# Selecting each batch's LoRA A matrix by label-indexed DMAs from DRAM on the sync queue, in place of a resident table copied by GpSimd

A Trainium2 kernel in raw Bass, reviewed for correctness before it was run.

## The reference

~~~python
import numpy as np
import jax
import jax.numpy as jnp
def _softmax(x, axis=-1):
    return jax.nn.softmax(x, axis=axis)
def _gelu(x):
    return jax.nn.gelu(x, approximate=True)
def _silu(x):
    return jax.nn.silu(x)
def _sigmoid(x):
    return jax.nn.sigmoid(x)
def _layernorm(x, axis=-1, eps=1e-05):
    m = jnp.mean(x, axis=axis, keepdims=True)
    v = jnp.var(x, axis=axis, keepdims=True)
    return (x - m) / jnp.sqrt(v + eps)
def _scatter_add(tgt, idx, src, axis=0):
    return tgt.at[idx].add(src)
def _segment_sum(src, seg, n):
    return jax.ops.segment_sum(src, seg, n)
kernel_name = 'mk_cond_resid_d2_seqx_r8_f5f0dd'
def setup_inputs(seed: int=0):
    np.random.seed(seed)
    _w = jnp.asarray
    def _rec_inputs():
        import jax
        import jax.numpy as jnp
        _rk = jax.random.key(seed)
        x = -7.109e-05 + 0.9999 * jax.random.normal(jax.random.fold_in(_rk, 1), (64, 32, 512), jnp.float32)
        _lenS = 32 - jax.random.randint(jax.random.fold_in(_rk, 7), (64,), 0, max(1, 32 // 4) + 1, jnp.int32)
        _lenS2 = 32 - jax.random.randint(jax.random.fold_in(_rk, 8), (64,), 0, max(1, 32 // 4) + 1, jnp.int32)
        itok_B_0_15 = jax.random.randint(jax.random.fold_in(_rk, 11), (64,), 0, 16, jnp.int32)
        itok_B_0_2 = jax.random.randint(jax.random.fold_in(_rk, 12), (64,), 0, 3, jnp.int32)
        return (x, itok_B_0_15, itok_B_0_2)
    x, itok_B_0_15, itok_B_0_2 = _rec_inputs()
    def _L0_cond_setup():
        import jax, jax.numpy as jnp
        import numpy as np
        NUM_CONDITIONS = 16
        IN_CH = 32
        OUT_CH = 32
        B = 64
        T = 512
        key = jax.random.key(seed)
        k_x, k_w, k_c = jax.random.split(key, 3)
        x = jax.random.normal(k_x, (B, IN_CH, T), dtype=jnp.float32)
        bound = float(np.sqrt(6.0 / IN_CH))
        weights = jax.random.uniform(k_w, (NUM_CONDITIONS, IN_CH, OUT_CH), dtype=jnp.float32, minval=-bound, maxval=bound)
        condition = jax.random.randint(k_c, (B,), 0, NUM_CONDITIONS, dtype=jnp.int64)
        return {'x': x, 'weights': weights, 'condition': condition}
    _L0_cond_all = _L0_cond_setup()
    _L0_cond_in = {k: v for k, v in _L0_cond_all.items() if k in ('weights',)}
    del _L0_cond_all
    def _L1_cond_setup():
        import jax, jax.numpy as jnp
        import numpy as np
        B, S, D_IN, D_OUT = (4, 256, 512, 512)
        R, NUM_LABELERS = (32, 5)
        LORA_SCALING = 16 / 32
        key = jax.random.key(seed)
        k1, k2, k3, k4, k5 = jax.random.split(key, 5)
        x = jax.random.normal(k1, (B, S, D_IN), dtype=jnp.float32)
        labeler_index = jax.random.randint(k2, (B,), 0, NUM_LABELERS, dtype=jnp.int64)
        W = jax.random.normal(k3, (D_OUT, D_IN), dtype=jnp.float32) * 0.02
        lora_A = jax.random.normal(k4, (NUM_LABELERS, D_IN, R), dtype=jnp.float32) * 0.02
        lora_B_w = jax.random.normal(k5, (D_OUT, R), dtype=jnp.float32) * 0.02
        return {'x': x, 'labeler_index': labeler_index, 'W': W, 'lora_A': lora_A, 'lora_B_w': lora_B_w}
    _L1_cond_all = _L1_cond_setup()
    _L1_cond_in = {k: v for k, v in _L1_cond_all.items() if k in ('W', 'lora_A', 'lora_B_w')}
    del _L1_cond_all
    return {'x': x, 'itok_B_0_15': itok_B_0_15, 'itok_B_0_2': itok_B_0_2, 'L0_cond_weights': _L0_cond_in['weights'], 'L1_cond_W': _L1_cond_in['W'], 'L1_cond_lora_A': _L1_cond_in['lora_A'], 'L1_cond_lora_B_w': _L1_cond_in['lora_B_w']}
def reference(x, itok_B_0_15, itok_B_0_2, L0_cond_weights, L1_cond_W, L1_cond_lora_A, L1_cond_lora_B_w):
    import jax
    import jax.numpy as jnp
    def _L0_cond_ref(x, weights, condition):
        import jax, jax.numpy as jnp
        import numpy as np
        NUM_CONDITIONS = 16
        IN_CH = 32
        OUT_CH = 32
        B = 64
        T = 512
        W = weights[condition]
        return jnp.einsum('bct,bcd->bdt', x, W)
    def _L1_cond_ref(x, labeler_index, W, lora_A, lora_B_w):
        import jax, jax.numpy as jnp
        import numpy as np
        B, S, D_IN, D_OUT = (4, 256, 512, 512)
        R, NUM_LABELERS = (32, 5)
        LORA_SCALING = 16 / 32
        base = jnp.einsum('bsi,oi->bso', x, W)
        labelers_A = lora_A[labeler_index]
        low = jnp.einsum('bsi,bir->bsr', x, labelers_A)
        delta = jnp.einsum('bsr,or->bso', low, lora_B_w) * LORA_SCALING
        return base + delta
    x = x + _L0_cond_ref(x, L0_cond_weights, itok_B_0_15)
    x = x + _L1_cond_ref(x, itok_B_0_2, L1_cond_W, L1_cond_lora_A, L1_cond_lora_B_w)
    return x
_drawn_inputs = setup_inputs
def setup_inputs(seed=0):
    import zlib
    import numpy as np
    out = dict(_drawn_inputs(seed))
    spreads = {}
    factors = {}
    for name, (base, spread) in spreads.items():
        noise = np.random.default_rng([zlib.crc32(name.encode()), seed]).standard_normal(out[name].shape)
        drawn = base * np.exp(spread * noise) if base else spread * noise
        out[name] = jnp.asarray(drawn.astype(out[name].dtype))
    for name, factor in factors.items():
        out[name] = (out[name] * factor).astype(out[name].dtype)
    return out
~~~

## The kernel before

This version passed the check below.

~~~python
from contextlib import ExitStack
import concourse.bass as bass
from concourse import mybir
F32 = mybir.dt.float32
F32R = mybir.dt.float32r
I32 = mybir.dt.int32
ALU = mybir.AluOpType
COPY = mybir.ActivationFunctionType.Copy
P = 128
def conditioned_lora_kernel(nc, x, cond, label, W0, W, A, Bw, out):
    B, S, T = x.shape
    NL, _, R = A.shape
    O = W.shape[0]
    BT = P // S
    TILES = B // BT
    PAIRS = TILES // 2
    QUADS = TILES // 4
    QS = 4 * BT
    C = T // P
    OC = O // P
    Q = P // R
    WARM = 6
    H = O // 2
    E = O // 4
    W_ORDER = (1, 0, 3, 2)
    assert S == R == 32 and T == O == 512
    J = T // Q
    assert J == P and C == J // R and C == Q and OC == Q
    x_pair = x.rearrange("(k b) s (q j) -> k q s b j", b=2 * BT, q=Q)
    x_tile = x.rearrange("(k b) s t -> k (b s) t", b=BT)
    A_cols = A.rearrange("l (p c) r -> p l (c r)", c=C)
    Bw_cols = Bw.rearrange("(p o) r -> p (o r)", o=OC)
    out_rows = out.rearrange("(k b) s t -> k s b t", b=BT)
    W0_rows = W0.rearrange("n c d -> (n c) d")
    with ExitStack() as ctx:
        def sb(name, shape, dt=F32):
            return ctx.enter_context(nc.sbuf_tensor(name, shape, dt))
        def ps(name, shape):
            return ctx.enter_context(nc.psum_tensor(name, shape, F32))
        def sem(name):
            return ctx.enter_context(nc.semaphore(name))
        warm = sb("warm", [P, P], F32R)
        ident = sb("ident", [P, P])
        fold_id = sb("fold_id", [P, R])
        p_num = sb("p_num", [P, 1])
        group = sb("group", [P, 1])
        row_of = sb("row_of", [P, 1])
        cond_i = sb("cond_i", [1, B], I32)
        label_i = sb("label_i", [1, B], I32)
        a_at = sb("a_at", [1, B], I32)
        cond_r = sb("cond_r", [1, B], F32R)
        ones_r = sb("ones_r", [1, P], F32R)
        cond_all = sb("cond_all", [P, B])
        w0_row = sb("w0_row", [P, TILES], I32)
        w_sb = sb("w_sb", [P, OC, T])
        a_sb = sb("a_sb", [P, NL * C * R])
        a_sel = sb("a_sel", [P, B, C * R])
        bw_sb = sb("bw_sb", [P, OC, R])
        bw_rep = sb("bw_rep", [P, OC, Q, R])
        b_stack = sb("b_stack", [P, O], F32R)
        m_hi = sb("m_hi", [P, C, O], F32R)
        m_lo = sb("m_lo", [P, C, O], F32R)
        w0_sel = sb("w0_sel", [P, TILES, S])
        x_rows = sb("x_rows", [P, 2, T])
        x_sb = sb("x_sb", [P, 2, 2, BT, J])
        xt = sb("xt", [P, 2, 2, C, P])
        xt_hi = sb("xt_hi", [P, 2, C, 2 * P], F32R)
        xt_lo = sb("xt_lo", [P, 2, C, 2 * P], F32R)
        mix = sb("mix", [P, 4, S])
        u_sb = sb("u_sb", [P, 4, O])
        low_rep = sb("low_rep", [P, 4, Q, R])
        low_stack = sb("low_stack", [P, 4 * P], F32R)
        y_sb = sb("y_sb", [P, QUADS - 1, BT, O])
        y_two = sb("y_two", [P, BT, H])
        y_one = sb("y_one", [P, 2, BT, E])
        p_y = [ps(f"p_y{i}", [P, O]) for i in range(4)]
        p_u = [ps(f"p_u{i}", [P, O]) for i in range(2)]
        p_low = ps("p_low", [P, O])
        p_fold = ps("p_fold", [P, O])
        p_end = [p_u[0], p_u[1], p_low, p_fold]
        s_cond_in = sem("s_cond_in")
        s_label_in = sem("s_label_in")
        s_bw_in = sem("s_bw_in")
        s_a_in = sem("s_a_in")
        s_w_in = [sem(f"s_w_in{i}") for i in range(OC)]
        s_rows_in = [sem(f"s_rows_in{i}") for i in range(2)]
        s_x_in = [sem(f"s_x_in{i}") for i in range(2)]
        s_w0_in = [sem(f"s_w0_in{i}") for i in range(QUADS)]
        s_y_out = sem("s_y_out")
        s_warm = sem("s_warm")
        s_pool = sem("s_pool")
        s_group = sem("s_group")
        s_ones = sem("s_ones")
        s_cond = sem("s_cond")
        s_cond_all = sem("s_cond_all")
        s_cond_sb = sem("s_cond_sb")
        s_row_of = sem("s_row_of")
        s_w0_row = sem("s_w0_row")
        s_a_at = sem("s_a_at")
        s_a_sel = sem("s_a_sel")
        s_diag = sem("s_diag")
        s_diag_right = sem("s_diag_right")
        s_bw_rep = sem("s_bw_rep")
        s_bT = sem("s_bT")
        s_bhi = sem("s_bhi")
        s_blo = sem("s_blo")
        s_m = sem("s_m")
        s_mhi = sem("s_mhi")
        s_mlo = sem("s_mlo")
        s_rows_t = sem("s_rows_t")
        s_rows_xt = sem("s_rows_xt")
        s_xt = sem("s_xt")
        s_xhi = sem("s_xhi")
        s_xlo = sem("s_xlo")
        s_low = sem("s_low")
        s_low_rep = sem("s_low_rep")
        s_fold = sem("s_fold")
        s_stack = sem("s_stack")
        s_stack_lo = sem("s_stack_lo")
        s_u = sem("s_u")
        s_u_even = sem("s_u_even")
        s_u_odd = sem("s_u_odd")
        s_mix = sem("s_mix")
        s_y = sem("s_y")
        s_y_copied = sem("s_y_copied")
        s_two = sem("s_two")
        s_one = sem("s_one")
        s_end_act = sem("s_end_act")
        s_end_dve = sem("s_end_dve")
        left, right = slice(0, H), slice(H, O)
        halves = (left, right)
        blk = ctx.enter_context(nc.Block())
        @blk.sync
        def _(sp):
            def load(p, slot):
                for q in range(Q):
                    sp.dma_start(x_sb[R * q:R * (q + 1), slot].rearrange("s u b j -> s (u b) j"),
                                 x_pair[p, q]).then_inc(s_x_in[slot], 16)
            def store(k):
                sp.wait_ge(s_y_copied, BT * (k + 1))
                for j in range(4):
                    sp.dma_start(out_rows[4 * k + j], y_sb[S * j:S * (j + 1), k]).then_inc(s_y_out, 16)
            def load_next(p):
                sp.wait_ge(s_xt, 2 * (p - 2))
                load(p, p % 2)
            sp.dma_start(x_rows[:, 0], x_tile[0]).then_inc(s_rows_in[0], 16)
            for o in W_ORDER:
                sp.dma_start(w_sb[:, o], W[P * o:P * (o + 1), :]).then_inc(s_w_in[o], 16)
            sp.dma_start(x_rows[:, 1], x_tile[1]).then_inc(s_rows_in[1], 16)
            sp.dma_start(a_sb[:].rearrange("p (l n) -> p l n", l=NL), A_cols).then_inc(s_a_in, 16)
            load(1, 1)
            load(2, 0)
            load_next(3)
            load_next(4)
            load_next(5)
            store(0)
            load_next(6)
            load_next(7)
            store(1)
            store(2)
            sp.wait_ge(s_two, BT)
            for j in range(4):
                sp.dma_start(out_rows[TILES - 4 + j // 2][:, :, halves[j % 2]],
                             y_two[S * j:S * (j + 1)]).then_inc(s_y_out, 16)
            sp.wait_ge(s_one, BT)
            for j in range(4):
                sp.dma_start(out_rows[TILES - 2][:, :, E * j:E * (j + 1)],
                             y_one[S * j:S * (j + 1), 0]).then_inc(s_y_out, 16)
            sp.wait_ge(s_end_act, 2)
            sp.wait_ge(s_end_dve, 2)
            for j in range(2):
                sp.dma_start(out_rows[TILES - 1][:, :, E * j:E * (j + 1)],
                             y_one[S * j:S * (j + 1), 1]).then_inc(s_y_out, 16)
            sp.wait_ge(s_y_out, 16 * (4 * (QUADS - 1) + 12))
        @blk.gpsimd
        def _(pool):
            nc.gpsimd.iota(p_num[:], pattern=[[0, 1]], base=0, channel_multiplier=1,
                           allow_small_or_imprecise_dtypes=True).then_inc(s_pool, 1)
            pool.wait_ge(s_pool, 1)
            nc.gpsimd.memset(ident[:], 0.0).then_inc(s_pool, 1)
            pool.wait_ge(s_pool, 2)
            nc.gpsimd.affine_select(out=ident[:], in_=ident[:], compare_op=ALU.not_equal, fill=1.0, base=0,
                                    pattern=[[-1, P]], channel_multiplier=1).then_inc(s_pool, 1)
            pool.wait_ge(s_pool, 3)
            nc.gpsimd.memset(fold_id[:], 0.0).then_inc(s_pool, 1)
            for j in range(Q):
                pool.wait_ge(s_pool, 4 + j)
                nc.gpsimd.affine_select(out=fold_id[:], in_=fold_id[:], compare_op=ALU.not_equal, fill=1.0,
                                        base=-R * j, pattern=[[-1, R]], channel_multiplier=1).then_inc(s_pool, 1)
            pool.wait_ge(s_cond_in, 16)
            nc.gpsimd.tensor_copy(cond_r[:], cond_i[:]).then_inc(s_cond, 1)
            pool.wait_ge(s_label_in, 16)
            nc.gpsimd.tensor_scalar(label_i[:], label_i[:], 0, NL - 1, ALU.max, ALU.min).then_inc(s_a_at, 1)
            pool.wait_ge(s_a_at, 1)
            nc.gpsimd.tensor_scalar(a_at[:], label_i[:], C * R, None, ALU.mult).then_inc(s_a_at, 1)
            for o in W_ORDER[2:]:
                pool.wait_ge(s_w_in[o], 16)
                w_diag = w_sb[:, o, P * o:P * (o + 1)]
                nc.gpsimd.tensor_tensor(w_diag, w_diag, ident[:], ALU.add).then_inc(s_diag_right, 1)
            def gather(t):
                nc.gpsimd.indirect_dma_start(
                    out=w0_sel[:, t, :], out_offset=None, in_=W0_rows,
                    in_offset=bass.IndirectOffsetOnAxis(ap=w0_row[:, t:t + 1], axis=0),
                ).then_inc(s_w0_in[t // 4], 16)
            def select_a(k):
                first = QS * k
                _, ats = nc.values_load_multi_w_load_instructions(
                    a_at[0:1, first:first + QS], engines=(mybir.EngineType.Pool,), min_val=0,
                    max_val=(NL - 1) * C * R,
                    skip_runtime_bounds_check_because="the label was clamped to 0..NL-1 on the chip")
                for i in range(QS):
                    nc.gpsimd.tensor_copy(a_sel[:, first + i], a_sb[:, bass.ds(ats[i], C * R)]).then_inc(s_a_sel, 1)
            def mix_of(k):
                pool.wait_ge(s_w0_in[k], 64)
                if k:
                    pool.wait_ge(s_y, k)
                nc.gpsimd.tensor_tensor(mix[:], w0_sel[:, 4 * k:4 * k + 4],
                                        fold_id[:].unsqueeze(1).broadcast_to([P, 4, S]), ALU.add).then_inc(s_mix, 1)
            pool.wait_ge(s_a_at, 2)
            pool.wait_ge(s_a_in, 16)
            select_a(0)
            pool.wait_ge(s_group, BT)
            pool.wait_ge(s_row_of, 1)
            pool.wait_ge(s_cond_sb, 1)
            cond_v = cond_all[:].rearrange("p (k b) -> p b k", b=BT)
            for j in range(BT):
                quarter = slice(R * j, R * (j + 1))
                if j:
                    pool.wait_ge(s_w0_row, j)
                nc.gpsimd.tensor_scalar(w0_row[quarter], cond_v[quarter, j], float(S), row_of[quarter, 0:1],
                                        ALU.mult, ALU.add).then_inc(s_w0_row, 1)
            pool.wait_ge(s_w0_row, BT)
            for t in range(4):
                gather(t)
            mix_of(0)
            for k in range(1, QUADS):
                select_a(k)
                for t in range(4 * k, 4 * k + 4):
                    gather(t)
                mix_of(k)
        @blk.scalar
        def _(act):
            act.dma_start(cond_i[:], cond.unsqueeze(0)).then_inc(s_cond_in, 16)
            act.dma_start(label_i[:], label.unsqueeze(0)).then_inc(s_label_in, 16)
            act.dma_start(bw_sb[:].rearrange("p o r -> p (o r)"), Bw_cols).then_inc(s_bw_in, 16)
            def split_rows(u, bank):
                act.wait_ge(s_rows_t, u + 1)
                nc.scalar.activation(xt_hi[:, 0, :, P * u:P * (u + 1)],
                                     bank[:].rearrange("p (c r) -> p c r", c=C), COPY).then_inc(s_xhi, 1)
            def split_x(t):
                slot, u = t // 2 % 2, t % 2
                act.wait_ge(s_xt, t - 1)
                if t >= 4:
                    act.wait_ge(s_u, 2 * (t // 2) - 2)
                nc.scalar.activation(xt_hi[:, slot, :, P * u:P * (u + 1)], xt[:, slot, u], COPY).then_inc(s_xhi, 1)
            def copy_u(t, bank):
                act.wait_ge(s_u, t + 1)
                nc.scalar.activation(u_sb[:, t % 4], bank[:], COPY).then_inc(s_u_even, 1)
            def copy_y(k, i):
                act.wait_ge(s_y, k + 1)
                nc.scalar.activation(y_sb[:, k, i], p_y[i][:], COPY).then_inc(s_y_copied, 1)
            def split_m(half, b):
                act.wait_ge(s_m, 2 * half + b + 1)
                nc.scalar.activation(m_hi[:, 2 * b:2 * b + 2, halves[half]],
                                     p_y[2 * half + b][:].rearrange("p (c o) -> p c o", c=2), COPY).then_inc(s_mhi, 1)
            def stack_low(k):
                act.wait_ge(s_fold, k + 1)
                nc.scalar.activation(low_stack[:], p_fold[:], COPY).then_inc(s_stack, 1)
            split_rows(0, p_low)
            act.wait_ge(s_bw_in, 16)
            nc.scalar.activation(bw_rep[:], bw_sb[:].unsqueeze(2).broadcast_to([P, OC, Q, R]), COPY).then_inc(s_bw_rep, 1)
            split_m(0, 0)
            split_m(0, 1)
            split_rows(1, p_fold)
            split_m(1, 0)
            split_m(1, 1)
            act.wait_ge(s_bT, 1)
            nc.scalar.activation(b_stack[:].rearrange("q (p o) -> q p o", o=OC),
                                 p_y[0][:].rearrange("q (o p) -> q p o", o=OC), COPY, scale=0.5).then_inc(s_bhi, 1)
            split_x(2)
            split_x(3)
            stack_low(0)
            copy_u(0, p_u[0])
            split_x(4)
            split_x(5)
            copy_u(2, p_y[2])
            for k in range(1, QUADS):
                split_x(4 * k + 2)
                split_x(4 * k + 3)
                stack_low(k)
                copy_y(k - 1, 0)
                copy_y(k - 1, 1)
                copy_u(4 * k, p_u[0])
                copy_y(k - 1, 2)
                copy_y(k - 1, 3)
                if k < QUADS - 1:
                    split_x(4 * k + 4)
                    split_x(4 * k + 5)
                copy_u(4 * k + 2, p_u[0])
            for i in range(BT):
                act.wait_ge(s_y, QUADS)
                nc.scalar.activation(y_two[:, i], p_y[i][:, 0:H], COPY).then_inc(s_two, 1)
            for i in range(BT):
                act.wait_ge(s_y, QUADS + 1)
                nc.scalar.activation(y_one[:, 0, i], p_y[i][:, 0:E], COPY).then_inc(s_one, 1)
            for i in range(2):
                act.wait_ge(s_y, QUADS + 2)
                nc.scalar.activation(y_one[:, 1, i], p_u[i][:, 0:E], COPY).then_inc(s_end_act, 1)
            act.wait_ge(s_end_act, 2)
            act.wait_ge(s_end_dve, 2)
            for j in range(2, 4):
                act.dma_start(out_rows[TILES - 1][:, :, E * j:E * (j + 1)],
                              y_one[S * j:S * (j + 1), 1]).then_inc(s_y_out, 16)
        @blk.vector
        def _(dve):
            def transpose_x(t):
                p, u = t // 2, t % 2
                slot = p % 2
                if u == 0:
                    dve.wait_ge(s_x_in[slot], 16 * Q * ((p + 1) // 2))
                    if p >= 3:
                        dve.wait_ge(s_xlo, 2 * p - 2)
                        dve.wait_ge(s_low, (p - 2) // 2 + 1)
                if p == 2:
                    dve.wait_ge(s_low, 1)
                    dve.wait_ge(s_rows_xt, 2)
                nc.vector.transpose(xt[:, slot, u].rearrange("p c (b s) -> p c b s", s=S),
                                    x_sb[:, slot, u].rearrange("p b (i c) -> p c b i", c=C)).then_inc(s_xt, 1)
            def split_rows(u, bank):
                dve.wait_ge(s_xhi, u + 1)
                cols = slice(P * u, P * (u + 1))
                nc.vector.tensor_tensor(xt_lo[:, 0, :, cols], bank[:].rearrange("p (c r) -> p c r", c=C),
                                        xt_hi[:, 0, :, cols].bitcast(F32), ALU.subtract).then_inc(s_xlo, 1)
            def keep_rows(u, bank):
                nc.vector.tensor_copy(xt[:, 0, u], bank[:].rearrange("p (c r) -> p c r", c=C)).then_inc(s_rows_xt, 1)
            def split_x(t):
                slot, u = t // 2 % 2, t % 2
                dve.wait_ge(s_xhi, t + 1)
                cols = slice(P * u, P * (u + 1))
                nc.vector.tensor_tensor(xt_lo[:, slot, :, cols], xt[:, slot, u], xt_hi[:, slot, :, cols].bitcast(F32),
                                        ALU.subtract).then_inc(s_xlo, 1)
            def copy_u(t, bank, cols=slice(0, O), part=0):
                dve.wait_ge(s_u, t + 1 + part)
                nc.vector.tensor_copy(u_sb[:, t % 4, cols], bank[:, cols]).then_inc(s_u_odd, 1)
            def copy_low(k):
                dve.wait_ge(s_low, k + 1)
                nc.vector.tensor_copy(low_rep[:], p_low[:, 0:P].rearrange("p (u r) -> p u r", u=4).unsqueeze(2)
                                      .broadcast_to([P, 4, Q, R])).then_inc(s_low_rep, 1)
            def rest_of_low(k):
                dve.wait_ge(s_stack, k + 1)
                nc.vector.tensor_tensor(low_stack[2 * R:P], p_fold[2 * R:P], low_stack[2 * R:P].bitcast(F32),
                                        ALU.subtract).then_inc(s_stack_lo, 1)
            def diag_w(k):
                o = W_ORDER[k]
                dve.wait_ge(s_w_in[o], 16)
                w_diag = w_sb[:, o, P * o:P * (o + 1)]
                nc.vector.tensor_tensor(w_diag, w_diag, ident[:], ALU.add).then_inc(s_diag, 1)
            def split_m(half, b):
                dve.wait_ge(s_mhi, 2 * half + b + 1)
                two, cols = slice(2 * b, 2 * b + 2), halves[half]
                nc.vector.tensor_tensor(m_lo[:, two, cols], p_y[2 * half + b][:].rearrange("p (c o) -> p c o", c=2),
                                        m_hi[:, two, cols].bitcast(F32), ALU.subtract).then_inc(s_mlo, 1)
            nc.vector.memset(warm[:].bitcast(F32), 1.0).then_inc(s_warm, 1)
            for j in range(BT):
                nc.vector.memset(group[R * j:R * (j + 1)], float(j)).then_inc(s_group, 1)
            dve.wait_ge(s_group, BT)
            dve.wait_ge(s_pool, 1)
            nc.vector.scalar_tensor_tensor(row_of[:], group[:], -float(R), p_num[:], ALU.mult,
                                           ALU.add).then_inc(s_row_of, 1)
            dve.wait_ge(s_warm, 1)
            nc.vector.tensor_copy(ones_r[:], warm[0:1, :].bitcast(F32)).then_inc(s_ones, 1)
            dve.wait_ge(s_pool, 3)
            diag_w(0)
            diag_w(1)
            split_rows(0, p_low)
            dve.wait_ge(s_cond_all, 1)
            nc.vector.tensor_copy(cond_all[:], p_fold[:, 0:B]).then_inc(s_cond_sb, 1)
            split_m(0, 0)
            split_m(0, 1)
            split_rows(1, p_fold)
            split_m(1, 0)
            split_m(1, 1)
            keep_rows(0, p_low)
            keep_rows(1, p_fold)
            transpose_x(2)
            transpose_x(3)
            dve.wait_ge(s_bhi, 1)
            for j in (1, 3):
                at = slice(R * j, R * (j + 1))
                nc.vector.scalar_tensor_tensor(b_stack[at].rearrange("q (p o) -> q p o", o=OC),
                                               p_y[0][at].rearrange("q (o p) -> q p o", o=OC), 0.5,
                                               b_stack[at].bitcast(F32).rearrange("q (p o) -> q p o", o=OC),
                                               ALU.mult, ALU.subtract).then_inc(s_blo, 1)
            split_x(2)
            copy_low(0)
            split_x(3)
            transpose_x(4)
            rest_of_low(0)
            transpose_x(5)
            copy_u(1, p_u[1])
            split_x(4)
            split_x(5)
            transpose_x(6)
            transpose_x(7)
            copy_u(3, p_y[3])
            for k in range(1, QUADS):
                t = 4 * k
                more = k < QUADS - 1
                copy_low(k)
                if more:
                    transpose_x(t + 4)
                rest_of_low(k)
                split_x(t + 2)
                split_x(t + 3)
                if more:
                    transpose_x(t + 5)
                copy_u(t + 1, p_u[1])
                if more:
                    split_x(t + 4)
                    split_x(t + 5)
                    transpose_x(t + 6)
                    transpose_x(t + 7)
                    copy_u(t + 3, p_u[1])
            copy_u(TILES - 1, p_u[1], left)
            copy_u(TILES - 1, p_low, right, part=1)
            for i in range(2, BT):
                dve.wait_ge(s_y, QUADS + 2)
                nc.vector.tensor_copy(y_one[:, 1, i], p_end[i][:, 0:E]).then_inc(s_end_dve, 1)
        @blk.tensor
        def _(pe):
            mm = nc.tensor.matmul
            def low_quad(k):
                pe.wait_ge(s_a_sel, QS * (k + 1))
                for u in range(4):
                    for c in range(C):
                        for b in range(BT):
                            last = mm(p_low[S * b:S * (b + 1), R * u:R * (u + 1)],
                                      xt[:, u // 2, u % 2, c, S * b:S * (b + 1)],
                                      a_sel[:, QS * k + BT * u + b, R * c:R * (c + 1)],
                                      start=(c == 0), stop=(c == C - 1))
                last.then_inc(s_low, 1)
            def spread_low(k):
                pe.wait_ge(s_low_rep, k + 1)
                for u in range(4):
                    last = mm(p_fold[:, P * u:P * (u + 1)], low_rep[:, u], ident[:],
                              start=(u == 0), stop=(u == 3), is_transpose=True)
                last.then_inc(s_fold, 1)
            def main_tile(bank, slot, u, cols=slice(0, O), half=None, chunks=range(C)):
                to = bank[:, cols]
                rows = slice(P * u, P * (u + 1))
                for c in chunks:
                    if half is not None:
                        pe.wait_ge(s_mlo, 2 * half + c // 2 + 1)
                    mm(to, xt_hi[:, slot, c, rows], m_hi[:, c, cols], start=(c == 0 and half != 1), stop=False)
                    mm(to, xt_hi[:, slot, c, rows], m_lo[:, c, cols], start=False, stop=False)
                    mm(to, xt_lo[:, slot, c, rows], m_hi[:, c, cols], start=False, stop=False)
            def delta_tile(bank, u, cols=slice(0, O)):
                mm(bank[:, cols], low_stack[:, P * u:P * (u + 1)], b_stack[:, cols],
                   start=False, stop=True).then_inc(s_u, 1)
            def mix_product(to, cols, i, j, tile, at):
                return mm(to[S * j:S * (j + 1), cols], mix[S * i:S * (i + 1), tile], u_sb[S * i:S * (i + 1), tile, at],
                          start=True, stop=True)
            def mix_quad():
                for i in range(BT):
                    for j in range(4):
                        last = mix_product(p_y[i], slice(0, O), i, j, j, slice(0, O))
                last.then_inc(s_y, 1)
            def mix_two():
                for i in range(BT):
                    for j in range(4):
                        last = mix_product(p_y[i], left, i, j, j // 2, halves[j % 2])
                last.then_inc(s_y, 1)
            def mix_one(banks, tile):
                for i in range(BT):
                    for j in range(4):
                        last = mix_product(banks[i], slice(0, E), i, j, tile, slice(E * j, E * (j + 1)))
                last.then_inc(s_y, 1)
            def transpose_w(k):
                half, o = k // 2, W_ORDER[k]
                rows_t = w_sb[:, o].rearrange("p (t c) -> p c t", c=C)
                for c in range(C):
                    at = H * (c % 2) + P * (o % 2)
                    last = mm(p_y[2 * half + c // 2][:, at:at + P], rows_t[:, c], ident[:],
                              start=(k % 2 == 0 and c % 2 == 0), stop=(k % 2 == 1 and c % 2 == 1), is_transpose=True)
                    if k % 2 == 1 and c % 2 == 1:
                        last.then_inc(s_m, 1)
            def transpose_rows(u, bank):
                pe.wait_ge(s_rows_in[u], 16)
                rows_t = x_rows[:, u].rearrange("p (t c) -> p c t", c=C)
                for c in range(C):
                    last = mm(bank[:, P * c:P * (c + 1)], rows_t[:, c], ident[:], start=(c == 0), stop=(c == C - 1),
                              is_transpose=True)
                last.then_inc(s_rows_t, 1)
            def transpose_b(bank):
                pe.wait_ge(s_bw_rep, 1)
                for o in range(OC):
                    last = mm(bank[:, P * o:P * (o + 1)], bw_rep[:, o], ident[:],
                              start=(o == 0), stop=(o == OC - 1), is_transpose=True)
                last.then_inc(s_bT, 1)
            pe.wait_ge(s_warm, 1)
            for i in range(WARM):
                mm(p_low[:], warm[:], warm[:].unsqueeze(1).broadcast_to([P, 4, P]), start=True, stop=True)
            pe.wait_ge(s_pool, 3)
            transpose_rows(0, p_low)
            pe.wait_ge(s_cond, 1)
            pe.wait_ge(s_ones, 1)
            mm(p_fold[:, 0:B], ones_r[:], cond_r[:], start=True, stop=True).then_inc(s_cond_all, 1)
            pe.wait_ge(s_diag, 1)
            transpose_w(0)
            pe.wait_ge(s_diag, 2)
            transpose_w(1)
            pe.wait_ge(s_diag_right, 1)
            transpose_w(2)
            pe.wait_ge(s_diag_right, 2)
            transpose_w(3)
            pe.wait_ge(s_cond_sb, 1)
            transpose_rows(1, p_fold)
            pe.wait_ge(s_xlo, 1)
            main_tile(p_u[0], 0, 0, left, half=0)
            transpose_b(p_y[0])
            pe.wait_ge(s_xlo, 2)
            main_tile(p_u[1], 0, 1, left, half=0)
            main_tile(p_u[0], 0, 0, right, half=1)
            main_tile(p_u[1], 0, 1, right, half=1)
            pe.wait_ge(s_rows_xt, 2)
            pe.wait_ge(s_xt, 2)
            low_quad(0)
            pe.wait_ge(s_xlo, 3)
            main_tile(p_y[2], 1, 0, chunks=(0, 1))
            spread_low(0)
            main_tile(p_y[2], 1, 0, chunks=(2, 3))
            pe.wait_ge(s_bhi, 1)
            pe.wait_ge(s_blo, 2)
            pe.wait_ge(s_stack_lo, 1)
            delta_tile(p_u[0], 0)
            delta_tile(p_u[1], 1)
            delta_tile(p_y[2], 2)
            pe.wait_ge(s_xlo, 4)
            main_tile(p_y[3], 1, 1)
            delta_tile(p_y[3], 3)
            def begin_quad(k):
                pe.wait_ge(s_xt, 4 * k + 2)
                low_quad(k)
                pe.wait_ge(s_u_even, 2 * k)
                pe.wait_ge(s_u_odd, 2 * k)
                pe.wait_ge(s_mix, k)
                if k > 1:
                    pe.wait_ge(s_y_copied, BT * (k - 1))
                mix_quad()
                spread_low(k)
                pe.wait_ge(s_xlo, 4 * k + 1)
                main_tile(p_u[0], 0, 0)
                pe.wait_ge(s_stack_lo, k + 1)
                delta_tile(p_u[0], 0)
                pe.wait_ge(s_xlo, 4 * k + 2)
                main_tile(p_u[1], 0, 1)
                delta_tile(p_u[1], 1)
                pe.wait_ge(s_u_even, 2 * k + 1)
                pe.wait_ge(s_xlo, 4 * k + 3)
                main_tile(p_u[0], 1, 0)
                delta_tile(p_u[0], 2)
                pe.wait_ge(s_u_odd, 2 * k + 1)
                pe.wait_ge(s_xlo, 4 * k + 4)
            for k in range(1, QUADS - 1):
                begin_quad(k)
                main_tile(p_u[1], 1, 1)
                delta_tile(p_u[1], 3)
            begin_quad(QUADS - 1)
            pe.wait_ge(s_mix, QUADS)
            pe.wait_ge(s_y_copied, BT * (QUADS - 1))
            mix_two()
            main_tile(p_u[1], 1, 1, left)
            delta_tile(p_u[1], 3, left)
            main_tile(p_low, 1, 1, right)
            delta_tile(p_low, 3, right)
            pe.wait_ge(s_u_even, TILES // 2)
            pe.wait_ge(s_two, BT)
            mix_one(p_y, 2)
            pe.wait_ge(s_u_odd, TILES // 2 + 1)
            mix_one(p_end, 3)
_INS = ["x", "itok_B_0_15", "itok_B_0_2", "L0_cond_weights", "L1_cond_W", "L1_cond_lora_A", "L1_cond_lora_B_w"]
def kernel(**inputs):
    import numpy as np
    import concourse.bacc as bacc
    from concourse.bass_utils import run_bass_kernel_spmd
    nc = bacc.Bacc("TRN2", target_bir_lowering=False, num_devices=1)
    arrays, args = {}, []
    for name in _INS:
        a = np.ascontiguousarray(inputs[name])
        arrays[f"in_{name}"] = a
        args.append(nc.dram_tensor(f"in_{name}", a.shape, mybir.dt.from_np(a.dtype), kind="ExternalInput").ap())
    shape = inputs["x"].shape
    out = nc.dram_tensor("out_0", shape, F32, kind="ExternalOutput").ap()
    conditioned_lora_kernel(nc, *args, out)
    r = run_bass_kernel_spmd(nc, [arrays], core_ids=[0])
    return r.results[0]["out_0"]
~~~

## The change

The change drops the resident table `a_sb` and the 64 GpSimd copies that picked each batch's A matrix out of it. The sync engine now loads the clamped labels into registers, sixteen at a time, and issues one DMA per batch from `A_rows[label]` straight into `a_sel`. These loads are interleaved with the x loads and output stores, quad by quad. Per quad, GpSimd is left with the W0 gathers and the mix additions, and TensorE waits on `s_a_sel` in DMA units of 16.

~~~diff
--- before.py
+++ after.py
@@ -27,9 +27,9 @@
     J = T // Q
     assert J == P and C == J // R and C == Q and OC == Q
     x_pair = x.rearrange("(k b) s (q j) -> k q s b j", b=2 * BT, q=Q)
     x_tile = x.rearrange("(k b) s t -> k (b s) t", b=BT)
-    A_cols = A.rearrange("l (p c) r -> p l (c r)", c=C)
+    A_rows = A.rearrange("l (p c) r -> l p (c r)", c=C)
     Bw_cols = Bw.rearrange("(p o) r -> p (o r)", o=OC)
     out_rows = out.rearrange("(k b) s t -> k s b t", b=BT)
     W0_rows = W0.rearrange("n c d -> (n c) d")
     with ExitStack() as ctx:
@@ -46,15 +46,13 @@
         group = sb("group", [P, 1])
         row_of = sb("row_of", [P, 1])
         cond_i = sb("cond_i", [1, B], I32)
         label_i = sb("label_i", [1, B], I32)
-        a_at = sb("a_at", [1, B], I32)
         cond_r = sb("cond_r", [1, B], F32R)
         ones_r = sb("ones_r", [1, P], F32R)
         cond_all = sb("cond_all", [P, B])
         w0_row = sb("w0_row", [P, TILES], I32)
         w_sb = sb("w_sb", [P, OC, T])
-        a_sb = sb("a_sb", [P, NL * C * R])
         a_sel = sb("a_sel", [P, B, C * R])
         bw_sb = sb("bw_sb", [P, OC, R])
         bw_rep = sb("bw_rep", [P, OC, Q, R])
         b_stack = sb("b_stack", [P, O], F32R)
@@ -80,9 +78,8 @@
         p_end = [p_u[0], p_u[1], p_low, p_fold]
         s_cond_in = sem("s_cond_in")
         s_label_in = sem("s_label_in")
         s_bw_in = sem("s_bw_in")
-        s_a_in = sem("s_a_in")
         s_w_in = [sem(f"s_w_in{i}") for i in range(OC)]
         s_rows_in = [sem(f"s_rows_in{i}") for i in range(2)]
         s_x_in = [sem(f"s_x_in{i}") for i in range(2)]
         s_w0_in = [sem(f"s_w0_in{i}") for i in range(QUADS)]
@@ -95,9 +92,9 @@
         s_cond_all = sem("s_cond_all")
         s_cond_sb = sem("s_cond_sb")
         s_row_of = sem("s_row_of")
         s_w0_row = sem("s_w0_row")
-        s_a_at = sem("s_a_at")
+        s_label = sem("s_label")
         s_a_sel = sem("s_a_sel")
         s_diag = sem("s_diag")
         s_diag_right = sem("s_diag_right")
         s_bw_rep = sem("s_bw_rep")
@@ -142,21 +139,34 @@
                     sp.dma_start(out_rows[4 * k + j], y_sb[S * j:S * (j + 1), k]).then_inc(s_y_out, 16)
             def load_next(p):
                 sp.wait_ge(s_xt, 2 * (p - 2))
                 load(p, p % 2)
+            def select_a(k):
+                first = QS * k
+                if k == 0:
+                    sp.wait_ge(s_label, 1)
+                _, labels = nc.values_load_multi_w_load_instructions(
+                    label_i[0:1, first:first + QS], engines=(mybir.EngineType.SP,), min_val=0, max_val=NL - 1,
+                    skip_runtime_bounds_check_because="the label was clamped to 0..NL-1 on the chip")
+                for i in range(QS):
+                    sp.dma_start(a_sel[:, first + i], A_rows[bass.ds(labels[i], 1)].rearrange("l p n -> (l p) n")
+                                 ).then_inc(s_a_sel, 16)
             sp.dma_start(x_rows[:, 0], x_tile[0]).then_inc(s_rows_in[0], 16)
             for o in W_ORDER:
                 sp.dma_start(w_sb[:, o], W[P * o:P * (o + 1), :]).then_inc(s_w_in[o], 16)
             sp.dma_start(x_rows[:, 1], x_tile[1]).then_inc(s_rows_in[1], 16)
-            sp.dma_start(a_sb[:].rearrange("p (l n) -> p l n", l=NL), A_cols).then_inc(s_a_in, 16)
             load(1, 1)
+            select_a(0)
             load(2, 0)
             load_next(3)
+            select_a(1)
             load_next(4)
             load_next(5)
+            select_a(2)
             store(0)
             load_next(6)
             load_next(7)
+            select_a(3)
             store(1)
             store(2)
             sp.wait_ge(s_two, BT)
             for j in range(4):
@@ -189,11 +199,9 @@
                                         base=-R * j, pattern=[[-1, R]], channel_multiplier=1).then_inc(s_pool, 1)
             pool.wait_ge(s_cond_in, 16)
             nc.gpsimd.tensor_copy(cond_r[:], cond_i[:]).then_inc(s_cond, 1)
             pool.wait_ge(s_label_in, 16)
-            nc.gpsimd.tensor_scalar(label_i[:], label_i[:], 0, NL - 1, ALU.max, ALU.min).then_inc(s_a_at, 1)
-            pool.wait_ge(s_a_at, 1)
-            nc.gpsimd.tensor_scalar(a_at[:], label_i[:], C * R, None, ALU.mult).then_inc(s_a_at, 1)
+            nc.gpsimd.tensor_scalar(label_i[:], label_i[:], 0, NL - 1, ALU.max, ALU.min).then_inc(s_label, 1)
             for o in W_ORDER[2:]:
                 pool.wait_ge(s_w_in[o], 16)
                 w_diag = w_sb[:, o, P * o:P * (o + 1)]
                 nc.gpsimd.tensor_tensor(w_diag, w_diag, ident[:], ALU.add).then_inc(s_diag_right, 1)
@@ -201,25 +209,14 @@
                 nc.gpsimd.indirect_dma_start(
                     out=w0_sel[:, t, :], out_offset=None, in_=W0_rows,
                     in_offset=bass.IndirectOffsetOnAxis(ap=w0_row[:, t:t + 1], axis=0),
                 ).then_inc(s_w0_in[t // 4], 16)
-            def select_a(k):
-                first = QS * k
-                _, ats = nc.values_load_multi_w_load_instructions(
-                    a_at[0:1, first:first + QS], engines=(mybir.EngineType.Pool,), min_val=0,
-                    max_val=(NL - 1) * C * R,
-                    skip_runtime_bounds_check_because="the label was clamped to 0..NL-1 on the chip")
-                for i in range(QS):
-                    nc.gpsimd.tensor_copy(a_sel[:, first + i], a_sb[:, bass.ds(ats[i], C * R)]).then_inc(s_a_sel, 1)
             def mix_of(k):
                 pool.wait_ge(s_w0_in[k], 64)
                 if k:
                     pool.wait_ge(s_y, k)
                 nc.gpsimd.tensor_tensor(mix[:], w0_sel[:, 4 * k:4 * k + 4],
                                         fold_id[:].unsqueeze(1).broadcast_to([P, 4, S]), ALU.add).then_inc(s_mix, 1)
-            pool.wait_ge(s_a_at, 2)
-            pool.wait_ge(s_a_in, 16)
-            select_a(0)
             pool.wait_ge(s_group, BT)
             pool.wait_ge(s_row_of, 1)
             pool.wait_ge(s_cond_sb, 1)
             cond_v = cond_all[:].rearrange("p (k b) -> p b k", b=BT)
@@ -233,9 +230,8 @@
             for t in range(4):
                 gather(t)
             mix_of(0)
             for k in range(1, QUADS):
-                select_a(k)
                 for t in range(4 * k, 4 * k + 4):
                     gather(t)
                 mix_of(k)
         @blk.scalar
@@ -429,9 +425,9 @@
         @blk.tensor
         def _(pe):
             mm = nc.tensor.matmul
             def low_quad(k):
-                pe.wait_ge(s_a_sel, QS * (k + 1))
+                pe.wait_ge(s_a_sel, 16 * QS * (k + 1))
                 for u in range(4):
                     for c in range(C):
                         for b in range(BT):
                             last = mm(p_low[S * b:S * (b + 1), R * u:R * (u + 1)],
~~~

## The check

The check is the build for the chip, then a run in the instruction-level simulator with its race detector on. The run must end, and the outputs must be finite and agree with the reference within bounds. The ways it can end:

A. it passes
B. a data race: two accesses to the same memory (SBUF, PSUM or DRAM) that nothing orders, a PSUM bank conflict among them
C. a semaphore race: a wait that different increments can meet, or an increment or clear that is not ordered with a wait and can change what the wait sees
D. deadlock or hang: instructions wait on each other for ever, whether the build finds the cycle, the simulator stops, or the run times out
E. NaN or inf turns up in an output or on the way
F. wrong values: finite, but they differ from the reference by more than the check allows
G. a read of memory that was never written or still holds another tile's data, or an access out of bounds
H. the build refuses the kernel: no space, an operand or instruction that the hardware rules do not allow, or a check of the builder such as low-precision accumulation
I. the chip stops the program with an error

## The review, before the run

The sizes are BT = 4, TILES = 16, QUADS = 4, QS = 16 and B = 64.

**Least trusted: one semaphore for four batches of DMAs.** `select_a(k)` issues 16 DMAs, each with `.then_inc(s_a_sel, 16)`, so each quad adds 256. TensorE waits with `pe.wait_ge(s_a_sel, 16 * QS * (k + 1))`, that is 256, 512, 768 and 1024. The totals are right. What matters is whether quad k+1's DMAs can be in flight while the wait for quad k is still open.

- `select_a(1)` follows `load_next(3)`, whose only gate is `sp.wait_ge(s_xt, 2)`. Those two counts come from `transpose_x(2)` and `transpose_x(3)`. For p = 1 that function waits only on `s_x_in[1]`, never on `s_low`. TensorE itself waits `s_xt >= 2` before `low_quad(0)`, so SP and TensorE are released by the same event. SP never waits on `s_a_sel`. Nothing therefore orders the second 256 after the first DMAs land or after TensorE's wait for 256. A mixture of the two groups can satisfy that wait.
- `select_a(2)` follows `s_xt >= 6`. `transpose_x(4)` and `transpose_x(6)` both wait `s_low >= 1`, so it comes after `low_quad(0)`. It is not ordered after `low_quad(1)`, which waits for 512.
- `select_a(3)` follows `s_xt >= 10`, which implies `s_low >= 2`. It is not ordered after `low_quad(2)`, which waits for 768.

Only the last wait, 1024, equals everything ever added. The Trainium skill, under "DMA: Bandwidth & Descriptors", says a DMA's engines finish independently and that sharing a queue does not order completion. It also says that two in-flight DMAs on one semaphore can satisfy a cumulative wait early, so each in-flight slot needs its own.

The kernel's other loads follow that rule group by group. `s_w_in`, `s_rows_in` and `s_w0_in` are lists. `s_x_in[slot]` is added to again only after VectorE has consumed the previous load. The old `s_a_sel` was safe because it counted GpSimd copies, not DMAs.

In a simulated run quad 0 probably lands first, so the values could be right. A detector that checks which increments can meet a wait should still object. The same gap could be reported as an unordered write and read of `a_sel`, but the ambiguous wait is the more direct finding.

**Checked and found safe**
- `label_i`: the input DMA precedes GpSimd's clamp through `s_label_in`. The clamp precedes SP's register loads through `sp.wait_ge(s_label, 1)`. Later quads follow on the same engine, and the buffer is not written again.
- `a_sel`: each of the 64 slots is written once, so there is no reuse hazard. The removed `a_sb` and `a_at` have no remaining readers.
- Layout: `A_rows` has label stride 16384, partition stride 128 and 128 contiguous elements. `(l p)` with l = 1 gives [128, 128], matching `a_sel[:, first + i]`. The column order (c r) is the one `low_quad` already slices.
- Bounds: labels are clamped to 0..4, and the slice has size 1 on a dimension of 5.
- Deadlock: `select_a(0)` needs only the label clamp, which GpSimd reaches before its W waits. `load_next(4)` needs `low_quad(0)`, whose A loads are already issued. `select_a(2)` precedes `store(0)`. `select_a(3)` needs `low_quad(1)` through `s_xt >= 10` and, behind `store(0)`, also `s_y_copied >= 4`. No cycle appears.
- GpSimd: the gathers keep `s_w0_row`, and the mix keeps `s_w0_in[k]` and `s_y`. Neither relied on the removed copies.
- PSUM, x slots and output stores keep their previous ordering.
- Numerics: the same fp32 bytes reach the same matmuls.

**Smaller doubts.** SP now holds 16 label registers and forms dynamic DRAM addresses from them. The builder could refuse this, but the old code already loaded 16 values at a time on GpSimd.

Chances: A 13%, B 10%, C 67%, D 2%, E 0.5%, F 1%, G 1%, H 5%, I 0.5%.

Forecast: C

## The result

The version failed with a semaphore race.

~~~text
SemaphoreRace: SP (I-222) increments semaphore 126:s_a_sel from 256 to 272 and is not ordered after PE (I-1067)'s wait for it >= 256, which can be met by SP (I-100) (incremented it to 16), SP (I-105) (incremented it to 32), SP (I-110) (incremented it to 48), SP (I-115) (incremented it to 64), SP (I-120) (incremented it to 80), SP (I-125) (incremented it to 96), SP (I-130) (incremented it to 112), SP (I-135) (incremented it to 128), SP (I-140) (incremented it to 144), SP (I-145) (incremented it to 160), SP (I-150) (incremented it to 176), SP (I-155) (incremented it to 192), SP (I-160) (incremented it to 208), SP (I-165) (incremented it to 224), SP (I-170) (incremented it to 240), SP (I-175) (incremented it to 256) and also by SP (I-105) (incremented it to 32), SP (I-110) (incremented it to 48), SP (I-115) (incremented it to 64), SP (I-120) (incremented it to 80), SP (I-125) (incremented it to 96), SP (I-130) (incremented it to 112), SP (I-135) (incremented it to 128), SP (I-140) (incremented it to 144), SP (I-145) (incremented it to 160), SP (I-150) (incremented it to 176), SP (I-155) (incremented it to 192), SP (I-160) (incremented it to 208), SP (I-165) (incremented it to 224), SP (I-170) (incremented it to 240), SP (I-175) (incremented it to 256) and this update: on hardware th [cut]
~~~

## The repair

A later version passed the same check. Against the failing version:

~~~diff
--- before.py
+++ after.py
@@ -94,7 +94,7 @@
         s_row_of = sem("s_row_of")
         s_w0_row = sem("s_w0_row")
         s_label = sem("s_label")
-        s_a_sel = sem("s_a_sel")
+        s_a_sel = [sem(f"s_a_sel{i}") for i in range(QUADS)]
         s_diag = sem("s_diag")
         s_diag_right = sem("s_diag_right")
         s_bw_rep = sem("s_bw_rep")
@@ -149,7 +149,7 @@
                     skip_runtime_bounds_check_because="the label was clamped to 0..NL-1 on the chip")
                 for i in range(QS):
                     sp.dma_start(a_sel[:, first + i], A_rows[bass.ds(labels[i], 1)].rearrange("l p n -> (l p) n")
-                                 ).then_inc(s_a_sel, 16)
+                                 ).then_inc(s_a_sel[k], 16)
             sp.dma_start(x_rows[:, 0], x_tile[0]).then_inc(s_rows_in[0], 16)
             for o in W_ORDER:
                 sp.dma_start(w_sb[:, o], W[P * o:P * (o + 1), :]).then_inc(s_w_in[o], 16)
@@ -426,7 +426,7 @@
         def _(pe):
             mm = nc.tensor.matmul
             def low_quad(k):
-                pe.wait_ge(s_a_sel, 16 * QS * (k + 1))
+                pe.wait_ge(s_a_sel[k], 16 * QS)
                 for u in range(4):
                     for c in range(C):
                         for b in range(BT):
~~~

## Why

**The fault.** All 64 label-indexed DMAs raise one semaphore. `select_a(k)` issues QS = 16 of them, each ending in `.then_inc(s_a_sel, 16)`, so a quad adds 256. TensorE waits in `low_quad(k)` with `pe.wait_ge(s_a_sel, 16 * QS * (k + 1))`, which gives 256, 512, 768 and 1024. A running total of this kind identifies the first quad's DMAs only if no later DMA can add to it before the wait is met.

**The message, counted out.** I-100 to I-175 are the sixteen increments that take the semaphore from 0 to 256, so they are `select_a(0)`. I-222 takes it from 256 to 272, so it is the seventeenth, the first DMA of `select_a(1)`. Only `low_quad(0)` waits for 256, so I-1067 is that wait. The checker gives two ways to meet it. One is all sixteen first-quad DMAs. The other leaves out I-100 and counts I-222 in its place: 15 × 16 + 16 = 256. In the second way, the block that I-100 loads need not be there.

**Why nothing excludes the second way.** On SP, `select_a(1)` follows `load_next(3)`, whose wait is `s_xt >= 2 * (3 - 2) = 2`. On TensorE, `pe.wait_ge(s_xt, 2)` stands directly before `low_quad(0)`. Both engines wait for the same count, and nothing makes SP hold `select_a(1)` back until TensorE's wait for 256 is met. SP never waits on `s_a_sel`. Sharing the sync queue gives no order either: the Trainium skill, under "DMA: Bandwidth & Descriptors", says that completion is not first-in, first-out per issuing engine.

The version before used cumulative waits of the same kind and passed, but its increments came from `nc.gpsimd.tensor_copy`, one engine's copies. Moving the producer to DMAs removed the assumption that an Nth count means the first N items are done.

**The later quads, by reading.** `select_a(2)` follows `load_next(5)`, which waits `s_xt >= 6`. `begin_quad(1)` also opens with `s_xt >= 6`. `select_a(3)` follows `load_next(7)`, which waits `s_xt >= 10`, as does `begin_quad(2)`. The waits for 512 and 768 thus have the same weakness. The message printed names only the wait for 256. The wait for 1024 is the total of everything ever added and has no such alternative.

**The repair.** Three lines act together. `s_a_sel` becomes a list of QUADS semaphores, each DMA raises `s_a_sel[k]`, and `low_quad(k)` waits for `16 * QS` on `s_a_sel[k]`. Each semaphore now receives exactly 16 × 16 = 256 and the wait asks for 256. No other quad can contribute, so all sixteen of that quad's DMAs must have completed. This cures the fault rather than hiding it: the wait now proves that the quad's blocks of `a_sel` have landed. Nothing in the repair is unrelated. The order of DMAs on SP is untouched, and SP may still run ahead of TensorE, which does no harm because every `a_sel` slot is written once.

The sixteen DMAs within a quad still share one semaphore. That is sound because the only wait on it is for their full sum, and the repaired version passed.

**Not settled.** The tool text is cut off after "on hardware th". No run shows the wait being met early with wrong data.

## On a chip

It could do harm: TensorE might start `low_quad(0)` while a block of `a_sel` from the first quad has not fully landed, and so multiply by whatever bytes were in SBUF. This rests on the Trainium skill ("DMA: Bandwidth & Descriptors"), which reports stale reads on trn2 when two in-flight DMAs shared a semaphore. How often it would happen in this kernel, where the second quad is issued only after `s_xt` reaches 2, is not shown.

## The review in hindsight

The review named the cause and the letter. The deciding step was to compare what releases the two engines: "SP and TensorE are released by the same event. SP never waits on `s_a_sel`." From that it followed that the second 256 could mix with the first, which is what the tool reports with I-222 standing in for I-100.

It was also right to check that the totals were correct and not stop there, and to set the new semaphore beside `s_x_in[slot]`, `s_w0_in` and the old copy-counted `s_a_sel`.

It weighed the unordered write and read of `a_sel` as an alternative report and judged the ambiguous wait the more direct finding; the ambiguous wait is what the tool reported.

One phrase, which reports the skill's rule correctly, is wider than this repair needed: "each in-flight slot needs its own". The passing repair lets sixteen in-flight DMAs share a semaphore, because the only wait on it asks for their whole sum.

## What to carry to other kernels

When a change moves a producer from a compute engine to DMAs, recheck every cumulative wait on its semaphore, because a DMA count below the full total does not say which DMAs have landed if a later DMA can add to it before the wait is met. For each wait below the final total, find the line that keeps every later DMA on that semaphore from being issued before that wait is met. If there is none, give each group its own semaphore and wait for that group's full sum. Matching totals prove nothing about this.
